# A change to a kernel

A Trainium2 kernel in raw Bass. Each change is traced through the code before it is run; then its result is given, and at the end why.

## The inputs

From the reference program:

~~~python
kernel_name = 'mk_flamingo_gated_d1_seqx_r8_4a3878'
~~~

The reference program's inputs, by name, type and shape:

~~~text
x: float32 [16, 128, 128]
ctx_1024: float32 [16, 128, 128]
g_xattn: float32 [1]
g_ffn: float32 [1]
L0_xattn_Wq: float32 [128, 128]
L0_xattn_bq: float32 [128]
L0_xattn_Wk: float32 [128, 128]
L0_xattn_bk: float32 [128]
L0_xattn_Wv: float32 [128, 128]
L0_xattn_bv: float32 [128]
L0_xattn_Wo: float32 [128, 128]
L0_xattn_bo: float32 [128]
L0_ffn_gate_w: float32 [128, 8]
L0_ffn_gate_b: float32 [8]
L0_ffn_w1: float32 [8, 128, 512]
L0_ffn_b1: float32 [8, 512]
L0_ffn_w2: float32 [8, 512, 128]
L0_ffn_b2: float32 [8, 128]
~~~

## The kernel

This version passes the check below. Parts that the changes do not touch are left out, as marked.

~~~python
import numpy as np
import concourse.bass as bass
from concourse import mybir
from contextlib import ExitStack
SEQS, QLEN, D = 16, 128, 128
HEADS, HD = 16, 8
EXPERTS, HID = 8, 512
TOKENS = SEQS * QLEN
P = 128
CHUNK = 4
CT = CHUNK * QLEN
CHUNKS = SEQS // CHUNK
# ... lines 13 to 15 left out
HALVES = 2
ROWS = 64
RING = 2
NPART = 3
VW = HD + 1
VZ = 2 * VW
HC = HID // P
CAP = TOKENS + P
TILES = TOKENS // P + EXPERTS - 1
XW = D + EXPERTS
RW = 144
SCALE_AT, SHIFT_AT, TOKEN_AT = XW, XW + 1, XW + 2
# ... lines 28 to 36 stand in the diff
LATE_PACK = (("wo", D), ("wog", EXPERTS), ("gate_w", EXPERTS), ("centre", P), ("wo_rows", D), ("bo_col", 1),
             ("expert_no", EXPERTS), ("region", EXPERTS), ("upto", EXPERTS * EXPERTS), ("tiles_no", TILES),
             ("token_no", SEQS), ("row_no", 1), ("spare", RW))
HALF_PACK = (("identb", P), ("before", P))
ROW_PACK = (("bo", D), ("bog", EXPERTS), ("gate_b", EXPERTS), ("gates", 2))
TERM_PARTS = {"q": (0, 1, 2, 0, 1, 0), "k": (0, 0, 0, 1, 1, 2)}
def build(nc, io):
# ... lines 44 to 48 left out
    with ExitStack() as ctx:
        def sb(name, shape, dt=fp32):
            return ctx.enter_context(nc.sbuf_tensor(name, shape, dt))
        def sem(name):
            return ctx.enter_context(nc.semaphore(name))
# ... lines 54 to 56 left out
        def field(pack, fields, name, width=None):
            at = 0
# ... lines 59 to 65 left out
        (_, wog, gate_w, centre, wo_rows, bo_col, expert_no, region, upto, tiles_no, token_no, row_no, spare) = (
            field("late", LATE_PACK, n) for n, _ in LATE_PACK)
        upto = upto.rearrange("p (e f) -> p e f", e=EXPERTS)
        identb, before = (field("half", HALF_PACK, n) for n, _ in HALF_PACK)
        box = field("row", ROW_PACK, "bo", XW)
        _, bog, gate_b, gate_in = (field("row", ROW_PACK, n) for n, _ in ROW_PACK)
        gates = sb("gates", [P, 2])
        junk = sb("junk", [P, 1])
        onesb = sb("onesb", [P, P], bf16)
# ... lines 75 to 77 left out
        routed = sb("routed", [P, SEQS, RW])
# ... lines 79 to 96 left out
        oT = [sb(f"oT{u}", [P, HALVES, P]) for u in range(2)]
        rsum = sb("rsum", [P, PAIRS, 2])
        heads_out = sb("heads_out", [P, PAIRS, 2, HD])
        headsT = sb("headsT", [P, P])
# ... lines 101 to 108 stand in the diff
        count_i = sb("count_i", [P, EXPERTS], i32)
        full, ends, adjust, left, behind = (sb(n, [P, EXPERTS]) for n in ("full", "ends", "adjust", "left", "behind"))
        done = sb("done", [P, EXPERTS + 1])
# ... lines 112 to 118 left out
        tab = sb("tab", [1, 2 * TILES], i32)
        R, LOADS = 6, 12
# ... lines 121 to 134 left out
        pairs = [ctx.enter_context(nc.psum_tensor(f"pair{i}", [P, 2 * CT], fp32)) for i in range(3)]
        act_bank, dve_bank = (ctx.enter_context(nc.psum_tensor(f"bank{i}", [P, CT], fp32)) for i in (6, 7))
        bank = [pair[:, k * CT:(k + 1) * CT] for pair in pairs for k in range(2)]
        bank += [act_bank[:, :], dve_bank[:, :]]
        pv_out = act_bank[:, 0:HALVES * P].rearrange("p (t q) -> p t q", t=HALVES)
        heads_turned = act_bank[:, 256:384]
        max_turned = act_bank[0:4 * PAIRS, 384:384 + P // 2].bitcast(bf16)
# ... lines 142 to 148 stand in the diff
        s_cin = [sem(f"ctx_{c}_loaded") for c in range(CHUNKS)]
        s_slots = [sem(f"other_slots_{c}_filled") for c in range(CHUNKS)]
        s_clear = {n: sem(f"{n}_stack_cleared") for n in "kq"}
# ... lines 152 to 166 left out
        s_s2, s_exp, s_pv, s_ot, s_ott = (sem(n) for n in (
            "shifted_halves_ready", "probs_halves_ready", "pv_done", "pv_evacuated", "pv_transposed"))
        s_rs, s_norm, s_ht, s_htc, s_wo, s_x1 = (sem(n) for n in (
            "sums_inverted", "heads_normalised", "heads_transposed", "headsT_ready", "output_projected", "x1_ready"))
        s_st2, s_ag2, s_veps2, s_rstd2 = (sem(n) for n in ("x1_stats_ready", "x1_moments_ready", "x1_veps_ready", "x1_rstd_ready"))
        s_shift, s_gexp, s_oh, s_rank, s_routed = (sem(n) for n in (
            "gate_logits_shifted", "gate_exp_ready", "choice_ready", "ranks_ready", "row_places_ready"))
        s_scat, s_scat_last = sem("first_rows_scattered"), sem("last_rows_scattered")
        s_base = sem("next_group_bases_ready")
# ... lines 176 to 184 left out
        class Order:
            def __init__(self, eng, s):
                self.eng, self.sem, self.n, self.at = eng, s, 0, {}
# ... lines 188 to 190 left out
            def mark(self, ins, what):
                self.n += 1
                ins.then_inc(self.sem, 1)
                self.at[what] = self.n
            def need(self, what):
                self.eng.wait_ge(self.sem, self.at[what])
# ... lines 197 to 209 left out
        ROUTE, PLACE = {9: 0, 13: 1}, {11: 0}
# ... lines 211 to 225 left out
        home = {use: k % 3 for k, use in enumerate(uses)}
        ahead = {use: uses[k - 3] if k >= 3 else ("start", k, 0) for k, use in enumerate(uses)}
        for k, s in enumerate(range(SEQS - LAG_S2, SEQS)):
            for t, last in enumerate((("score", SEQS - 1, 0), ("shifted", SEQS - LAG_S2 - 1, 1))):
                home["shifted", s, t] = home[last]
                ahead["shifted", s, t] = ("shifted", s - 1, t) if k else last
        spare_pair = home["score", SEQS - 1, 1]
# ... lines 233 to 239 stand in the diff
                return bank[{"k": (0, 3), "q": (2, 5)}[n][c]]
            return bank[2 * home[n, c, 0]]
        def turned_bank(c):
            return bank[(1, 4)[c]] if c < 2 else bank[2 * home["k", c, 0] + 1]
# ... lines 244 to 250 stand in the diff
            return bank[5 + (t - EARLY + 1) % 2][:, 0:D]
        block = ctx.enter_context(nc.Block())
        @block.sync
        def _(sp):
            def load_x(c):
                sp.dma_start(x[:, chunk(c), 0:D], io["x"][:, chunk(c), :]).then_inc(s_xin[c], 16)
            def load_ctx(c):
                sp.dma_start(ctxT[:, c * CT:(c + 1) * CT], io["ctxT"][:, c * CT:(c + 1) * CT]).then_inc(s_cin[c], 16)
            def slots(c):
                zeros = io["zeros"].to_broadcast([2 * HD, PAIRS * CT])
                for n, slot, source in (("k", 6, io["minus"]), ("k", 7, zeros), ("q", 6, zeros), ("q", 7, zeros)):
                    sp.dma_start(stack[n][slot:P:SLOTS, c].rearrange("r g t -> r (g t)"), source).then_inc(s_slots[c], 16)
            def fill(n, c, k):
                if k == 0:
                    sp.wait_ge(s_high[n], c + 1)
                elif k == 1 and c == 0:
                    sp.wait_ge(s_mid[n], 1)
                else:
                    sp.wait_ge(s_low[n], c + 1)
                for s in range(TERMS):
                    if TERM_PARTS[n][s] == k:
                        sp.dma_start(stack[n][s:P:SLOTS, c], part[n][c % RING][:, k, :]).then_inc(s_stack[n][c], 16)
# ... lines 273 to 280 left out
            sp.wait_ge(s_clear["k"], 1)
            sp.dma_start(kst[6:P:32, 0].rearrange("r g t -> r (g t)"), io["minus"][0:2 * HD:4, :]).then_inc(s_slots[0], 16)
            sp.wait_ge(s_clear["q"], 1)
# ... lines 284 to 289 left out
            def padding():
                sp.dma_start(b2g[:, :, :].rearrange("p e d -> p (e d)"), io["b2"].to_broadcast([P, EXPERTS * D])).then_inc(s_b2, 16)
                sp.wait_ge(s_late, 16)
                fronts = rows_dram[0:EXPERTS * CAP, :].rearrange("(e r) w -> r e w", r=CAP)[0:P]
                sp.dma_start(fronts, spare.unsqueeze(1).to_broadcast([P, EXPERTS, RW])).then_inc(s_spare, 16)
                sp.dma_start(rows_dram[EXPERTS * CAP:EXPERTS * CAP + P, :], spare).then_inc(s_spare, 16)
# ... lines 296 to 298 left out
            for m in range(ACT_ROWS, SEQS):
                c, u = seq_of(m)
                sp.wait_ge(s_mtc, m + 1)
                sp.dma_start(qst[6:P:32, c, :, u], nmaxT[m % 2][:, :]).then_inc(s_mrow[m % 4], 16)
                if m in later:
                    later[m]()
# ... lines 305 to 323 stand in the diff
            order = Order(pool, s_pool)
            G = nc.gpsimd
            order.after(G.memset(power[:, :], -0.5))
# ... lines 327 to 330 left out
            def powers(c):
# ... lines 332 to 336 left out
                G.tensor_tensor(std[:, chunk(c)], veps[:, chunk(c)], rstd[:, chunk(c)], ALU.mult).then_inc(s_shift1, 1)
            def normalise(c):
                wait(pool, s_xt, c - RING + 1)
                for b in range(CHUNK):
                    at = c * CHUNK + b
                    ins = G.tensor_scalar(xn[c % RING][:, b, :], x[:, at, 0:D], rstd[:, at:at + 1], shift[:, at:at + 1],
                                          ALU.mult, ALU.add)
                ins.then_inc(s_xn["pool"], 1)
# ... lines 345 to 351 left out
            def add_bias(c):
# ... lines 353 to 357 left out
                G.tensor_tensor(x[:, chunk(c), :], x[:, chunk(c), :], box.unsqueeze(1).to_broadcast([P, CHUNK, XW]), ALU.add)\
                 .then_inc(s_xb, 1)
            def powers2(g):
                pool.wait_ge(s_veps2, g + 1)
# ... lines 362 to 370 stand in the diff
                order.after(G.tensor_copy(nmax[n % 2][:, :, 0, :], smax[n % 2][:, :, :]))
                G.tensor_tensor(nmax[n % 2][:, :, 1, :], smax[n % 2][:, :, :], nmax[n % 2][:, :, 0, :], ALU.subtract)\
                 .then_inc(s_nm, 1)
            def gate_b2():
                pool.wait_ge(s_b2, 16)
                G.tensor_scalar(b2g[:, :, :].rearrange("p e d -> p (e d)"), b2g[:, :, :].rearrange("p e d -> p (e d)"),
                                gates[:, 1:2], 0.0, ALU.mult, ALU.add).then_inc(s_b2g, 1)
# ... lines 378 to 409 left out
            powers2(1)
            split_max(13)
            scatter((0, 1))
# ... lines 413 to 422 stand in the diff
                if t == EARLY:
                    pool.wait_ge(s_again, 1)
                pool.wait_ge(s_tile[t % LOADS], 16 * (t // LOADS + 1))
                G.tensor_tensor(token[:, t:t + 1], rows[t][:, TOKEN_AT:TOKEN_AT + 1].bitcast(i32), again[:, t:t + 1], ALU.add)\
# ... lines 427 to 436 left out
        def _(act):
            A = nc.scalar.activation
            act.dma_start(packs["first"][:, :], io["first"]).then_inc(s_first, 16)
# ... lines 440 to 444 left out
            act.dma_start(packs["row"][:, :], io["row"].to_broadcast([P, packs["row"].shape[1]])).then_inc(s_row, 16)
# ... lines 446 to 460 left out
            def values(c):
                act.wait_ge(s_v, c + 1)
                for r in range(2):
                    at = r * (VZ + VW)
                    ins = A(vall[:, chunk(c), :, at:at + HD].rearrange("p b j d -> p (b j) d"),
# ... lines 466 to 493 left out
            def gate_exp(g):
                act.wait_ge(s_shift, g + 1)
                A(escore[:, group(g), :], shifted[:, group(g), :], ACT.Exp).then_inc(s_gexp, 1)
# ... lines 497 to 504 left out
            def copy_heads(h, turned=heads_turned):
                wait(act, s_wo, h)
# ... lines 507 to 546 left out
            act.wait_ge(s_pv, 14)
            copy_sums(13)
# ... lines 549 to 556 stand in the diff
            act.wait_ge(s_ht, 14)
            copy_heads(13, late_heads)
# ... lines 559 to 567 left out
            def scale_rows(t):
                act.wait_ge(s_tile[t % LOADS], 16 * (t // LOADS + 1))
                wait(act, s_tt, t - R + 1)
                A(scaled[t % R], rows[t][:, 0:D], ACT.Identity, bias=rows[t][:, SHIFT_AT:SHIFT_AT + 1],
                  scale=rows[t][:, SCALE_AT:SCALE_AT + 1]).then_inc(s_z, 1)
            def turn_rows(t):
                act.wait_ge(s_tt, t + 1)
                wait(act, s_up, t - R + 1)
                A(rowsT[t % R], bank[0][:, 0:P], ACT.Copy).then_inc(s_ttc, 1)
            def relu(t):
                act.wait_ge(s_up, t + 1)
                wait(act, s_down, t - R + 1)
                for c in range(HC if t < EARLY else HC - 1):
                    ins = A(hidT[t % R][:, c, :], bank[1 + t % 2][:, c * P:(c + 1) * P], ACT.Relu,
                            bias=w1cur[t % R][:, HID + c:HID + c + 1])
                ins.then_inc(s_ra, 1)
            act.wait_ge(s_taba, 1)
# ... lines 585 to 592 stand in the diff
                    scale_rows(t + 1)
                if t < TILES:
# ... lines 595 to 600 left out
        def _(dve):
            order = Order(dve, s_chain)
            V = nc.vector
# ... lines 604 to 610 stand in the diff
            V.memset(routed[:, :, SCALE_AT:RW], 0.0)
            def first_stats(c):
                dve.wait_ge(s_xin[c], 16)
                for b in range(c * CHUNK, (c + 1) * CHUNK):
                    ins = V.bn_stats(stats[:, b, :], x[:, b, 0:D])
                order.after(ins)
                for b in range(c * CHUNK, (c + 1) * CHUNK):
                    ins = V.bn_aggr(mv[:, b, :], stats[:, b, :])
                order.after(ins)
                V.tensor_scalar(veps[:, chunk(c)], mv[:, chunk(c), 1], EPS, None, ALU.add).then_inc(s_veps, 1)
            def take_rest(n, c):
                dve.wait_ge(s_high[n], c + 1)
                wait(dve, s_low[n], c - RING + 1)
                V.scalar_tensor_tensor(out=rest[n][c % RING][:, :], in0=front_bank(n, c), scalar=bk if n == "k" else bq,
                                       in1=part[n][c % RING][:, 0, :], op0=ALU.add, op1=ALU.subtract).then_inc(s_rest[n], 1)
            def low_part(n):
                dve.wait_ge(s_mid[n], 1)
                V.tensor_tensor(part[n][0][:, 2, :], rest[n][0][:, :], part[n][0][:, 1, :], ALU.subtract).then_inc(s_low[n], 1)
            def x_gate(c, where):
                V.tensor_tensor(x[:, chunk(c), D:XW], where.rearrange("p (t e) -> p t e", e=EXPERTS),
                                std[:, chunk(c)].unsqueeze(2).to_broadcast([P, CHUNK, EXPERTS]), ALU.mult).then_inc(s_xg, 1)
            first_stats(0)
            dve.wait_ge(s_rstd, 1)
            for b in range(CHUNK - 1):
                ins = V.tensor_scalar(xn[0][:, b, :], x[:, b, 0:D], mv[:, b, 0:1], rstd[:, b:b + 1], ALU.subtract, ALU.mult)
            ins.then_inc(s_xn["dve"], 1)
# ... lines 637 to 640 left out
            V.tensor_copy(gwc[:, :], bank[7][:, 0:EXPERTS]).then_inc(s_gwc, 1)
# ... lines 642 to 649 left out
            def first_gates():
# ... lines 651 to 653 left out
                V.tensor_copy(bog, bank[7][:, 16:24]).then_inc(s_wog, 1)
# ... lines 655 to 659 left out
            def maxima(q, t):
                if t == 0:
                    wait(dve, s_nm, q - 1)
                dve.wait_ge(s_s1, HALVES * q + t + 1)
# ... lines 664 to 666 left out
            def moments(j):
                dve.wait_ge(s_x1, j + 1)
                V.bn_stats(stats2[:, j, :], routed[:, j, 0:D]).then_inc(s_st2, 1)
            def gather_moments(j):
# ... lines 671 to 683 stand in the diff
                order.mark(V.tensor_tensor(logit[:, of, :], routed[:, of, D:XW], wide(rstd2[:, of]), ALU.mult), "logit")
# ... lines 685 to 714 stand in the diff
                order.need("apart")
                order.mark(V.scalar_tensor_tensor(out=lead[:, of], in0=escore[:, of, 1], scalar=0.0, in1=apart[:, of],
                                                  op0=ALU.is_gt, op1=ALU.mult), "lead")
# ... lines 718 to 728 stand in the diff
                V.reduce_sum(esum[:, of], escore[:, of, :], axis=AX.X)
                V.scalar_tensor_tensor(out=w_a[:, of], in0=lead[:, of], scalar=0.0, in1=escore[:, of, 1],
                                       op0=ALU.is_gt, op1=ALU.mult)
                order.mark(V.scalar_tensor_tensor(out=w_b[:, of], in0=lead[:, of], scalar=0.0, in1=escore[:, of, 0],
                                                  op0=ALU.is_le, op1=ALU.mult), "sums")
            def invert_sums(g):
                of = group(g)
                order.need("sums")
                V.reciprocal(erec[:, of], esum[:, of])
                order.mark(V.tensor_tensor(weight[:, of], w_a[:, of], w_b[:, of], ALU.add), "weight")
            def weigh_rows(g):
                of = group(g)
                order.need("weight")
                order.mark(V.tensor_tensor(weight[:, of], weight[:, of], erec[:, of], ALU.mult), "weight")
            def scale_rows(g):
                of = group(g)
                order.need("weight")
                order.mark(V.tensor_tensor(routed[:, of, SCALE_AT], weight[:, of], rstd2[:, of], ALU.mult), "scale")
            def shift_rows(g):
                of = group(g)
# ... lines 749 to 781 stand in the diff
                order.mark(V.reduce_sum(place[:, of], hit[:, of, :], axis=AX.X), "place")
            def round_places(g):
# ... lines 784 to 794 stand in the diff
                order.after(V.tensor_tensor(tab8[:, :, :], upto, of_each.unsqueeze(1).to_broadcast(E88), ALU.mult))
                order.after(V.reduce_sum(ends[:, :], tab8[:, :, :], axis=AX.X))
                order.after(V.tensor_tensor(past[:, 0:tiles, :], ends[:, :].unsqueeze(1).to_broadcast(shape),
                                            tiles_no[:, 0:tiles].unsqueeze(2).to_broadcast(shape), ALU.is_le))
                order.after(V.reduce_sum(tile_e[:, 0:tiles], past[:, 0:tiles, :], axis=AX.X))
                if tiles == LATE:
                    V.tensor_tensor(past_limit[:, :, :], past[:, :, :], limit_step[:, :].unsqueeze(1).to_broadcast(shape), ALU.mult)
                order.after(V.tensor_tensor(past[:, 0:tiles, :], past[:, 0:tiles, :],
# ... lines 803 to 810 stand in the diff
            def count_full():
                order.need("count")
                order.mark(V.tensor_copy(full[:, :], count_i[:, :]), "full")
# ... lines 814 to 839 left out
                order.mark(V.tensor_scalar(tab[:, 0:EARLY], tile_e[0:1, 0:EARLY], float(EXPERTS - 1), None, ALU.min), "tab")
            def write_starts():
# ... lines 842 to 844 left out
                V.tensor_tensor(tab[:, TILES:TILES + EARLY], tile_at[0:1, 0:EARLY], tile_r[0:1, 0:EARLY], ALU.add).then_inc(s_taba, 1)
# ... lines 846 to 851 left out
            def late_table():
# ... lines 853 to 867 left out
                V.tensor_tensor(tab[:, TILES + EARLY:2 * TILES], tile_r[0:1, :], tile_end[0:1, :], ALU.min).then_inc(s_tabb, 1)
                order.after(V.tensor_tensor(tile_at[:, :], tile_r[:, :], tile_end[:, :], ALU.subtract))
                V.tensor_scalar(again[:, EARLY:TILES], tile_at[:, :], row_no, float(TOKENS), ALU.is_gt, ALU.mult).then_inc(s_again, 1)
            def weighted_heads(v):
                V.reciprocal(rsum[:, :, :], turned[:, :, :, HD]).then_inc(s_rs, 1)
                dve.wait_ge(s_rs, v + 1)
                wait(dve, s_ht, v)
                V.tensor_tensor(heads_out[:, :, :, :], turned[:, :, :, 0:HD],
                                rsum[:, :, :].unsqueeze(3).to_broadcast([P, PAIRS, 2, HD]), ALU.mult).then_inc(s_norm, 1)
            def add_x(h, projected=projected):
                dve.wait_ge(s_xb, h // CHUNK + 1)
                V.scalar_tensor_tensor(out=routed[:, h, 0:XW], in0=projected, scalar=gates[:, 0:1], in1=x[:, h, :],
                                       op0=ALU.mult, op1=ALU.add).then_inc(s_x1, 1)
            for n in range(SEQS):
                q, m, s, v, h = items(n)
                g0, g1, g2, g3 = (ROUTE.get(n - k) for k in range(4))
# ... lines 884 to 905 left out
                if n == 0:
                    first_gates()
# ... lines 908 to 914 stand in the diff
                    round_places(g3)
                if j >= 0 and g0 is None:
# ... lines 917 to 924 stand in the diff
                    continue
                if n in FRONT_K:
# ... lines 927 to 931 left out
                if h is not None:
                    dve.wait_ge(s_wo, h + 1)
                if n in FRONT_G:
                    dve.wait_ge(s_xgp, FRONT_G[n] - 1)
                if n in PLACE:
                    dve.wait_ge(s_rank, PLACE[n] + 1)
# ... lines 938 to 943 left out
                if g0 is not None:
                    sort_logits(g0)
                if g1 is not None:
                    take_lead(g1)
# ... lines 948 to 1011 stand in the diff
            dve.wait_ge(s_wo, 15)
            add_x(14, late_projected)
            mark_past()
            moments(14)
# ... lines 1016 to 1021 stand in the diff
            write_experts()
            moments(SEQS - 1)
# ... lines 1024 to 1034 stand in the diff
            def copy_w1(t, e):
                wait(dve, s_up, t - R + 1)
                wait(dve, s_ra, t - R + 1)
# ... lines 1038 to 1042 left out
            def relu(t):
# ... lines 1044 to 1046 left out
                V.tensor_scalar(hidT[t % R][:, c, :], bank[3 + t % 2][:, 0:P], w1cur[t % R][:, HID + c:HID + c + 1], 0.0,
                                ALU.add, ALU.max).then_inc(s_rv, 1)
            def add_out(t):
                dve.wait_ge(s_down, max(t + 1, EARLY - 1))
                dve.wait_ge(s_xb2, t + 1)
                V.scalar_tensor_tensor(out=result[t], in0=out_place(t), scalar=gates[:, 1:2], in1=result[t],
                                       op0=ALU.mult, op1=ALU.add).then_inc(s_res, 1)
            dve.wait_ge(s_tabb, 1)
            dve.wait_ge(s_b2g, 1)
            dve.wait_ge(s_w1, EARLY)
# ... lines 1057 to 1073 left out
        def _(pe):
            M, T = nc.tensor.matmul, nc.tensor.transpose
# ... lines 1076 to 1078 left out
            def turn_x(c):
                for t in range(CHUNK):
                    ins = T(turned_bank(c)[:, t * P:(t + 1) * P], xn[c % RING][:, t, :], ident)
# ... lines 1082 to 1085 left out
            def project_v(c):
                for b in range(CHUNK):
                    at = c * CHUNK + b
                    ins = M(value_bank(c)[:, b * D:(b + 1) * D], ctxT[:, at * QLEN:(at + 1) * QLEN], wv, start=True, stop=True)
                ins.then_inc(s_v, 1)
            def gate_of_x(c, where):
                for b in range(CHUNK):
                    ins = M(where[:, b * EXPERTS:(b + 1) * EXPERTS], xnT[c % RING][:, tok(b)], gate_w, start=True, stop=True)
                return ins
            def keep_warm(times, where=bank[5]):
                for k in range(times):
                    M(where, onesb[:, :], onesb[:, 0:1].to_broadcast([P, CT]), start=True, stop=True)
# ... lines 1098 to 1122 left out
            def pair_free(use):
                kind, k, t = ahead[use]
                if kind == "score":
                    pe.wait_ge(s_mx, HALVES * k + t + 1)
                elif kind == "shifted":
                    pe.wait_ge(s_exp, HALVES * k + t + 1)
# ... lines 1129 to 1143 left out
            def scores(q, t):
# ... lines 1145 to 1151 left out
                for g in range(CHUNK * t, CHUNK * (t + 1)):
                    for hp in range(2):
                        at = CT * hp + P * (g % CHUNK)
                        ins = M(out[:, at:at + P], qst[rows64(hp), c, g, u], kst[rows64(hp), c, g, u], start=True, stop=True)
                ins.then_inc(s_s1, 1)
            def shifted_scores(s, t):
                c, u = seq_of(s)
                if t == 0:
                    pe.wait_ge(s_mrow[s % 4], 16 * (s // 4 + 1))
                pair_free(("shifted", s, t))
                out = pairs[home["shifted", s, t]]
                for g in range(CHUNK * t, CHUNK * (t + 1)):
                    for hp in range(2):
# ... lines 1165 to 1176 stand in the diff
                pe.wait_ge(s_vc, v // CHUNK + 1)
                for half in range(HALVES):
                    for r in range(2):
                        for j in range(CHUNK):
                            ins = M(pv_out[32 * j:32 * j + VZ, half, :], vall[:, v, CHUNK * half + j, VZ * r:VZ * (r + 1)],
                                    probs[v % 2][:, half, r, j, :], start=r == 0, stop=r == 1)
                ins.then_inc(s_pv, 1)
# ... lines 1184 to 1186 left out
            def turn_heads(h, out=heads_turned):
                pe.wait_ge(s_norm, h + 1)
                T(out, heads_out[:, :, :, :].rearrange("p j r d -> p (j r d)"), ident).then_inc(s_ht, 1)
            def turn_sums(v):
                pe.wait_ge(s_ot, v + 1)
                for half in range(HALVES):
                    ins = T(pv_turned[:, half * P:(half + 1) * P], oT[v % 2][:, half, :], ident)
                ins.then_inc(s_ott, 1)
            def project_out(h, out=projected):
                pe.wait_ge(s_htc, h + 1)
                M(out, headsT[:, :], wox, start=True, stop=True).then_inc(s_wo, 1)
            for n in range(SEQS):
# ... lines 1199 to 1217 left out
                if n == 0:
                    pe.wait_ge(s_vc, 1)
                    project_v(1)
                    gate_of_x(1, bank[7][:, 96:128]).then_inc(s_gox, 1)
# ... lines 1222 to 1233 left out
                if v is not None or h is not None or n in FRONT_G or n in PLACE:
                    pe.wait_ge(s_vc, 2)
                    wait(pe, s_norm, n - LAG_PV)
                    wait(pe, s_x1, n - LAG_HT)
                    wait(pe, s_xg, len([k for k in FRONT_G if k < n]) + 2)
                    wait(pe, s_base, len([k for k in PLACE if k < n]))
# ... lines 1240 to 1244 left out
                    gate_of_x(FRONT_G[n], gate_x).then_inc(s_xgp, 1)
                if n in PLACE:
                    rank(PLACE[n])
# ... lines 1248 to 1266 stand in the diff
            turn_heads(12, late_heads)
            turn_sums(13)
# ... lines 1269 to 1282 stand in the diff
            pe.wait_ge(s_htc, 14)
            turn_heads(14, late_heads)
            pe.wait_ge(s_norm, 15)
            turn_sums(15)
            pe.wait_ge(s_x1, 14)
            project_out(14, late_projected)
            pe.wait_ge(s_htc, 15)
            turn_heads(15, late_heads)
            pe.wait_ge(s_x1, 15)
# ... lines 1292 to 1300 stand in the diff
                pe.wait_ge(s_z, t + 1)
                wait(pe, s_ttc, t)
                T(bank[0][:, 0:P], scaled[t % R], ident).then_inc(s_tt, 1)
            def up(t):
# ... lines 1305 to 1307 left out
                wait(pe, s_rv, t - 1 - EARLY)
                for c in range(HC):
                    out = bank[1 + t % 2][:, c * P:(c + 1) * P] if t < EARLY or c < HC - 1 else bank[3 + t % 2][:, 0:P]
                    ins = M(out, w1cur[t % R][:, c * P:(c + 1) * P], rowsT[t % R], start=True, stop=True)
                ins.then_inc(s_up, 1)
            def down(t):
# ... lines 1314 to 1316 left out
                if t >= EARLY:
                    pe.wait_ge(s_res, t - 1)
                    pe.wait_ge(s_rv, t - EARLY + 1)
                pe.wait_ge(s_ra, t + 1)
                for c in range(HC):
                    ins = M(out_place(t), hidT[t % R][:, c, :], wexp[:, ds(e, 1), c * D:(c + 1) * D].rearrange("p a d -> p (a d)"),
                            start=c == 0, stop=c == HC - 1)
                ins.then_inc(s_down, 1)
# ... lines 1325 to 1331 left out
def kernel(x, ctx_1024, g_xattn, g_ffn, L0_xattn_Wq, L0_xattn_bq, L0_xattn_Wk, L0_xattn_bk, L0_xattn_Wv, L0_xattn_bv,
# ... lines 1333 to 1347 left out
    values = {
# ... lines 1349 to 1355 left out
        "expert_no": np.tile(e.astype(f), (P, 1)), "region": np.tile((e * CAP + P).astype(f), (P, 1)),
# ... lines 1357 to 1379 left out
~~~

## The check

Each version is built for the chip and then run in the instruction-level simulator with its race detector on. The run must end, and the outputs must be finite and agree with the reference within bounds. A version can fail by a data race, a semaphore race, a deadlock, NaN or inf, wrong values, a read of memory that it has not written, or a refusal by the build. The simulator fills memory that was never written with NaN and refuses most reads of bytes that still belong to an earlier tile. The race detector takes semaphore waits and drains, with what follows from them, as order. Queue order serves between TensorE's matmuls and transposes, except in the row-tile case below; on another engine it does not order a compute instruction's write after an earlier compute instruction's read, whatever the distance. It also counts as data races, when nothing orders them, two engines on one PSUM bank and 32-partition quadrant, reads included; two matmuls from different row tiles of one tiling mode into one bank and quadrant; and two Pool instructions in which different Q7 cores both read or both write the same 16 partitions, the cores being counted from each operand's start partition. A wait on an engine's compute instruction covers its earlier compute instructions. Most reads of SBUF or PSUM bytes last written under another tensor's name are refused, padding included.

## Change 1, to the kernel above

~~~diff
--- before.py
+++ after.py
@@ -28,9 +28,12 @@
 WROW = HID + HC * D + HC
 WARM = 10
 EPS = 1e-5
-GROUP = CHUNK
-GROUPS = SEQS // GROUP
-EARLY = -(-((SEQS - GROUP) * QLEN - EXPERTS * (P - 1)) // P)
+STARTS = (0, 4, 8, 12, 15, 16)
+GROUPS = len(STARTS) - 1
+GROUP = max(b - a for a, b in zip(STARTS, STARTS[1:]))
+FIRST = 3
+ROUTED = STARTS[FIRST]
+EARLY = -(-(ROUTED * QLEN - EXPERTS * (P - 1)) // P)
 LATE = TILES - EARLY
 FIRST_PACK = (("wk", D), ("bk", 1), ("wq", D), ("bq", 1), ("ident", P), ("bv", 1))
 VALUE_PACK = (("wv", D),)
@@ -101,8 +104,7 @@
         E3 = [P, SEQS, EXPERTS]
         logit, top, shifted, escore, hit = (sb(n, E3) for n in ("logit", "top", "shifted", "escore", "hit"))
         found = sb("found", E3, u32)
-        best2 = sb("best2", [P, SEQS, 2])
-        chosenb = [sb(f"chosenb{g}", [P, GROUP + 1, EXPERTS], bf16) for g in range(GROUPS)]
+        chosenb = [sb(f"chosenb{g}", [P, STARTS[g + 1] - STARTS[g] + 1, EXPERTS], bf16) for g in range(GROUPS)]
         apart, lead, pickno, esum, erec, w_a, w_b, weight, place = (
             sb(n, [P, SEQS]) for n in ("apart", "lead", "pickno", "esum", "erec", "w_a", "w_b", "weight", "place"))
         rowpos = sb("rowpos", [P, SEQS], u32)
@@ -142,7 +144,7 @@
         pv_turned = dve_bank[:, 0:HALVES * P]
         projected = dve_bank[:, 256:256 + XW]
         gate_x = dve_bank[:, 392:392 + CHUNK * EXPERTS]
-        ranks = dve_bank[:, 424:424 + (GROUP + 1) * EXPERTS].rearrange("p (t e) -> p t e", e=EXPERTS)
+        rank_bank = dve_bank[:, 424:424 + (GROUP + 1) * EXPERTS]
         s_first, s_wv, s_row, s_half, s_late, s_b2 = (
             sem(f"{n}_loaded") for n in ("first_pack", "value_pack", "row_pack", "half_pack", "late_pack", "b2_rows"))
         s_xin = [sem(f"x_{c}_loaded") for c in range(CHUNKS)]
@@ -233,7 +235,9 @@
         assert sorted({home["shifted", SEQS - 1, 0], home["shifted", SEQS - 1, 1], spare_pair}) == [0, 1, 2]
         late_turned, late_projected = bank[2 * spare_pair], bank[2 * spare_pair + 1][:, 0:XW]
         late_sums = bank[2 * home["shifted", SEQS - 1, 0]][:, 0:HALVES * P].rearrange("p (t q) -> p t q", t=HALVES)
-        late_ranks = bank[2 * home["shifted", SEQS - 1, 0] + 1][:, 0:(GROUP + 1) * EXPERTS].rearrange("p (t e) -> p t e", e=EXPERTS)
+        spare_ranks = bank[2 * spare_pair + 1][:, 0:(GROUP + 1) * EXPERTS]
+        def ranks_in(where, g):
+            return where[:, 0:(size(g) + 1) * EXPERTS].rearrange("p (t e) -> p t e", e=EXPERTS)
         late_heads, late_max = late_turned[:, 0:P], late_turned[0:4 * PAIRS, P:P + P // 2].bitcast(bf16)
         def front_bank(n, c):
             if c < 2:
@@ -244,7 +248,11 @@
         def value_bank(c):
             return bank[6] if c < 2 else bank[2 * home["q", c, 0] + 1]
         def group(g):
-            return slice(g * GROUP, (g + 1) * GROUP)
+            return slice(STARTS[g], STARTS[g + 1])
+        def size(g):
+            return STARTS[g + 1] - STARTS[g]
+        def group_of(t):
+            return sum(t >= at for at in STARTS[1:])
         def out_place(t):
             if t < EARLY - 1:
                 return bank[6][:, t * D:(t + 1) * D]
@@ -305,19 +313,26 @@
                 if m >= SEQS - EXPERTS:
                     e = m - (SEQS - EXPERTS)
                     sp.dma_start(wexp[:, e, :], io["wexp"][e * P:(e + 1) * P, :]).then_inc(s_wexp, 16)
-            def load_tile(t):
-                first = sp.value_load(tab[0:1, TILES + t:TILES + t + 1], min_val=0, max_val=EXPERTS * CAP)
+            def first_row(t):
+                return sp.value_load(tab[0:1, TILES + t:TILES + t + 1], min_val=0, max_val=EXPERTS * CAP)
+            def load_tile(t, first):
                 wait(sp, s_z, t - LOADS + 1)
                 sp.dma_start(rows[t], rows_dram[ds(first, P), :]).then_inc(s_tile[t % LOADS], 16)
             sp.wait_ge(s_taba, 1)
-            sp.wait_ge(s_scat, 16 * (SEQS - GROUP))
-            for t in range(EARLY):
-                load_tile(t)
+            at = [first_row(t) for t in range(2)]
+            sp.wait_ge(s_scat, 16 * ROUTED)
+            for t in range(2):
+                load_tile(t, at[t])
+            for t in range(2, EARLY):
+                load_tile(t, first_row(t))
             sp.wait_ge(s_tabb, 1)
+            at = [first_row(t) for t in range(EARLY, EARLY + 2)]
             sp.wait_ge(s_spare, 32)
-            sp.wait_ge(s_scat_last, 16 * GROUP)
-            for t in range(EARLY, TILES):
-                load_tile(t)
+            sp.wait_ge(s_scat_last, 16 * (SEQS - ROUTED))
+            for t in range(EARLY, EARLY + 2):
+                load_tile(t, at[t - EARLY])
+            for t in range(EARLY + 2, TILES):
+                load_tile(t, first_row(t))
             sp.wait_ge(s_out, 16 * TILES)
         @block.gpsimd
         def _(pool):
@@ -362,9 +377,9 @@
                 G.tensor_tensor(rstd2[:, group(g)], veps2[:, group(g)], power[:, group(g)], ALU.pow).then_inc(s_rstd2, 1)
             def scatter(seqs):
                 for t in seqs:
-                    pool.wait_ge(s_routed, t // GROUP + 1)
+                    pool.wait_ge(s_routed, group_of(t) + 1)
                     pool.indirect_dma_start(rows_dram, bass.IndirectOffsetOnAxis(ap=rowpos[:, t:t + 1], axis=0),
-                                            routed[:, t, :], None).then_inc(s_scat if t < SEQS - GROUP else s_scat_last, 16)
+                                            routed[:, t, :], None).then_inc(s_scat if t < ROUTED else s_scat_last, 16)
             def split_max(n):
                 pool.wait_ge(s_mx, HALVES * (n + 1))
                 wait(pool, s_mt, n - 1)
@@ -413,10 +428,11 @@
             split_max(14)
             scatter((2,))
             split_max(15)
-            scatter((3,))
+            scatter((3, 4))
             powers2(2)
-            scatter((4, 5, 6, 7, 8, 9, 10, 11))
+            scatter((5, 6, 7, 8, 9, 10, 11))
             powers2(3)
+            powers2(4)
             scatter((12, 13, 14, 15))
             last_token = pool.to_reg(TOKENS - 1)
             def find_tokens(t):
@@ -549,8 +565,8 @@
             act.wait_ge(s_ht, 13)
             copy_heads(12, late_heads)
             exponent(14, 1)
+            gate_exp(2)
             exponent(15, 0)
-            gate_exp(2)
             exponent(15, 1)
             act.wait_ge(s_pv, 15)
             copy_sums(14)
@@ -585,8 +601,8 @@
             act.wait_ge(s_wexp, 16 * EXPERTS)
             for t in range(EARLY):
                 copy_w1(t)
-                if t == 1:
-                    gate_exp(GROUPS - 1)
+                if FIRST + t < GROUPS:
+                    gate_exp(FIRST + t)
             scale_rows(0)
             for t in range(TILES + 1):
                 if t + 1 < TILES and t + 1 != EARLY:
@@ -604,7 +620,7 @@
             V.memset(onesb[:, :], 1.0).then_inc(s_ones, 1)
             V.memset(qst[:, 0].rearrange("p g t -> p (g t)").bitcast(fp32), 0.0).then_inc(s_clear["q"], 1)
             for g in range(GROUPS):
-                V.memset(chosenb[g][:, GROUP, :], 0.0)
+                V.memset(chosenb[g][:, size(g), :], 0.0)
             V.memset(done[:, EXPERTS:EXPERTS + 1], 0.0)
             V.memset(again[:, 0:EARLY], 0)
             V.memset(limit[:, EXPERTS:EXPERTS + 1], float(EXPERTS * CAP + P))
@@ -671,13 +687,12 @@
                 dve.wait_ge(s_st2, j + 1)
                 V.bn_aggr(mv2[:, j, :], stats2[:, j, :]).then_inc(s_ag2, 1)
             def second_veps(g):
-                dve.wait_ge(s_ag2, GROUP * (g + 1))
+                dve.wait_ge(s_ag2, STARTS[g + 1])
                 V.tensor_scalar(veps2[:, group(g)], mv2[:, group(g), 1], EPS, None, ALU.add).then_inc(s_veps2, 1)
-            GE = [P, GROUP, EXPERTS]
             def wide(a):
-                return a.unsqueeze(2).to_broadcast(GE)
-            def all_rows(a):
-                return a.unsqueeze(1).to_broadcast(GE)
+                return a.unsqueeze(2).to_broadcast([P, a.shape[1], EXPERTS])
+            def all_rows(a, g):
+                return a.unsqueeze(1).to_broadcast([P, size(g), EXPERTS])
             def scale_logits(g):
                 dve.wait_ge(s_rstd2, g + 1)
                 of = group(g)
@@ -685,30 +700,26 @@
             def bias_logits(g):
                 of = group(g)
                 order.need("logit")
-                order.mark(V.tensor_tensor(logit[:, of, :], logit[:, of, :], all_rows(gate_b), ALU.add), "logit")
+                order.mark(V.tensor_tensor(logit[:, of, :], logit[:, of, :], all_rows(gate_b, g), ALU.add), "logit")
             def sort_logits(g):
                 order.need("logit")
-                for t in range(g * GROUP, (g + 1) * GROUP):
+                for t in range(STARTS[g], STARTS[g + 1]):
                     ins = V.max(top[:, t, :], logit[:, t, :])
                 order.mark(ins, "top")
             def shift_logits(g):
                 of = group(g)
                 order.need("top")
-                V.tensor_tensor(shifted[:, of, :], top[:, of, :], top[:, of, 0:1].to_broadcast(GE), ALU.subtract)\
+                V.tensor_tensor(shifted[:, of, :], top[:, of, :], top[:, of, 0:1].to_broadcast([P, size(g), EXPERTS]), ALU.subtract)\
                  .then_inc(s_shift, 1)
             def find_experts(g):
                 order.need("top")
-                for t in range(g * GROUP, (g + 1) * GROUP):
+                for t in range(STARTS[g], STARTS[g + 1]):
                     ins = V.max_index(found[:, t, :], top[:, t, :], logit[:, t, :])
                 order.mark(ins, "found")
-            def take_best(g):
+            def how_far_apart(g):
                 of = group(g)
                 order.need("found")
-                order.mark(V.tensor_copy(best2[:, of, :], found[:, of, 0:2]), "best")
-            def how_far_apart(g):
-                of = group(g)
-                order.need("best")
-                order.mark(V.tensor_tensor(apart[:, of], best2[:, of, 1], best2[:, of, 0], ALU.subtract), "apart")
+                order.mark(V.tensor_tensor(apart[:, of], found[:, of, 1], found[:, of, 0], ALU.subtract), "apart")
             def take_lead(g):
                 of = group(g)
                 dve.wait_ge(s_gexp, g + 1)
@@ -718,11 +729,11 @@
             def pick_later(g):
                 of = group(g)
                 order.need("lead")
-                order.mark(V.scalar_tensor_tensor(out=pickno[:, of], in0=lead[:, of], scalar=0.0, in1=best2[:, of, 0],
+                order.mark(V.scalar_tensor_tensor(out=pickno[:, of], in0=lead[:, of], scalar=0.0, in1=found[:, of, 0],
                                                   op0=ALU.max, op1=ALU.add), "pick")
             def mark_choice(g):
                 order.need("pick")
-                V.tensor_tensor(chosenb[g][:, 0:GROUP, :], all_rows(expert_no), wide(pickno[:, group(g)]), ALU.is_equal)\
+                V.tensor_tensor(chosenb[g][:, 0:size(g), :], all_rows(expert_no, g), wide(pickno[:, group(g)]), ALU.is_equal)\
                  .then_inc(s_oh, 1)
             def sum_scores(g):
                 of = group(g)
@@ -749,33 +760,16 @@
                 order.need("scale")
                 V.scalar_tensor_tensor(out=routed[:, of, SHIFT_AT], in0=mv2[:, of, 0], scalar=-1.0, in1=routed[:, of, SCALE_AT],
                                        op0=ALU.mult, op1=ALU.mult)
-            def choose(g):
-                scale_logits(g)
-                bias_logits(g)
-                sort_logits(g)
-                shift_logits(g)
-                find_experts(g)
-                take_best(g)
-                how_far_apart(g)
-            def weigh(g):
-                take_lead(g)
-                pick_later(g)
-                mark_choice(g)
-                sum_scores(g)
-                invert_sums(g)
-                weigh_rows(g)
-                scale_rows(g)
-                shift_rows(g)
             def base(g):
                 return region if g == 0 else bases[:, g, :] if g < GROUPS else limit[:, 0:EXPERTS]
-            def add_bases(g, ranks=ranks):
-                of = group(g)
-                order.mark(V.tensor_tensor(hit[:, of, :], ranks[:, 0:GROUP, :], all_rows(base(g)), ALU.add), "hit")
-                V.tensor_tensor(base(g + 1), ranks[:, GROUP, :], base(g), ALU.add).then_inc(s_base, 1)
+            def add_bases(g, where=rank_bank):
+                of, ranks = group(g), ranks_in(where, g)
+                order.mark(V.tensor_tensor(hit[:, of, :], ranks[:, 0:size(g), :], all_rows(base(g), g), ALU.add), "hit")
+                V.tensor_tensor(base(g + 1), ranks[:, size(g), :], base(g), ALU.add).then_inc(s_base, 1)
             def keep_chosen(g):
                 of = group(g)
                 order.need("hit")
-                order.mark(V.tensor_tensor(hit[:, of, :], hit[:, of, :], chosenb[g][:, 0:GROUP, :], ALU.mult), "hit")
+                order.mark(V.tensor_tensor(hit[:, of, :], hit[:, of, :], chosenb[g][:, 0:size(g), :], ALU.mult), "hit")
             def sum_places(g):
                 of = group(g)
                 order.need("hit")
@@ -784,11 +778,6 @@
                 of = group(g)
                 order.need("place")
                 V.tensor_copy(rowpos[:, of], place[:, of]).then_inc(s_routed, 1)
-            def to_places(g):
-                add_bases(g)
-                keep_chosen(g)
-                sum_places(g)
-                round_places(g)
             E88 = [P, EXPERTS, EXPERTS]
             def past_ends(tiles, of_each):
                 shape = [P, tiles, EXPERTS]
@@ -803,8 +792,8 @@
                                             adjust[:, :].unsqueeze(1).to_broadcast(shape), ALU.mult))
                 order.after(V.reduce_sum(tile_r[:, 0:tiles], past[:, 0:tiles, :], axis=AX.X))
             def count_rows():
-                dve.wait_ge(s_base, GROUPS - 1)
-                order.mark(V.tensor_tensor(count_i[:, :], base(GROUPS - 1), region, ALU.subtract), "count")
+                dve.wait_ge(s_base, FIRST)
+                order.mark(V.tensor_tensor(count_i[:, :], base(FIRST), region, ALU.subtract), "count")
             def count_tiles():
                 order.need("count")
                 order.mark(V.tensor_scalar(count_i[:, :], count_i[:, :], 7, None, ALU.arith_shift_right), "count")
@@ -908,7 +897,7 @@
                 if g0 is not None:
                     scale_logits(g0)
                 if g1 is not None:
-                    take_best(g1)
+                    how_far_apart(g1)
                 if g2 is not None:
                     sum_scores(g2)
                 if g3 is not None:
@@ -917,8 +906,6 @@
                     gather_moments(j)
                 if g0 is not None:
                     bias_logits(g0)
-                if g1 is not None:
-                    how_far_apart(g1)
                 if g2 is not None:
                     invert_sums(g2)
                 if n == SEQS - 1:
@@ -948,64 +935,63 @@
                 if g2 is not None:
                     add_bases(g2)
                     weigh_rows(g2)
+            weigh_rows(1)
             dve.wait_ge(s_ott, 12)
+            weighted_heads(11)
+            scale_rows(1)
+            dve.wait_ge(s_rank, 2)
+            add_bases(1, spare_ranks)
+            shift_rows(1)
             dve.wait_ge(s_wo, 11)
-            weighted_heads(11)
             add_x(10)
-            weigh_rows(1)
+            keep_chosen(1)
             moments(10)
+            sum_places(1)
             gather_moments(10)
-            dve.wait_ge(s_rank, 2)
-            add_bases(1)
-            scale_rows(1)
+            round_places(1)
             dve.wait_ge(s_wo, 12)
             add_x(11, late_projected)
-            keep_chosen(1)
-            shift_rows(1)
             moments(11)
-            sum_places(1)
             gather_moments(11)
-            round_places(1)
             second_veps(2)
             dve.wait_ge(s_ott, 13)
             weighted_heads(12)
+            scale_logits(2)
+            bias_logits(2)
+            sort_logits(2)
+            shift_logits(2)
+            find_experts(2)
+            dve.wait_ge(s_wo, 13)
+            add_x(12, late_projected)
+            how_far_apart(2)
             dve.wait_ge(s_ott, 14)
             weighted_heads(13)
-            scale_logits(2)
-            dve.wait_ge(s_wo, 13)
-            add_x(12, late_projected)
-            bias_logits(2)
+            take_lead(2)
             moments(12)
-            sort_logits(2)
+            pick_later(2)
             gather_moments(12)
-            shift_logits(2)
-            find_experts(2)
-            take_best(2)
-            how_far_apart(2)
-            take_lead(2)
-            pick_later(2)
             mark_choice(2)
             sum_scores(2)
+            invert_sums(2)
+            weigh_rows(2)
             dve.wait_ge(s_rank, 3)
-            add_bases(2, late_ranks)
-            invert_sums(2)
+            add_bases(2)
+            scale_rows(2)
             keep_chosen(2)
-            weigh_rows(2)
             sum_places(2)
-            scale_rows(2)
             shift_rows(2)
+            count_rows()
             round_places(2)
             dve.wait_ge(s_ott, 15)
             weighted_heads(14)
-            count_rows()
+            count_tiles()
             dve.wait_ge(s_wo, 14)
             add_x(13, late_projected)
-            count_tiles()
+            count_full()
             moments(13)
-            count_full()
-            gather_moments(13)
             adjust_starts()
             spread_full()
+            gather_moments(13)
             dve.wait_ge(s_ott, 16)
             weighted_heads(15)
             sum_ends()
@@ -1016,6 +1002,7 @@
             number_experts()
             gather_moments(14)
             step_past()
+            second_veps(3)
             sum_steps()
             dve.wait_ge(s_wo, 16)
             add_x(15, late_projected)
@@ -1024,11 +1011,45 @@
             write_starts()
             gather_moments(SEQS - 1)
             second_veps(GROUPS - 1)
-            choose(GROUPS - 1)
+            scale_logits(3)
+            bias_logits(3)
+            sort_logits(3)
+            shift_logits(3)
+            scale_logits(4)
+            find_experts(3)
+            bias_logits(4)
+            how_far_apart(3)
+            sort_logits(4)
+            shift_logits(4)
+            find_experts(4)
+            take_lead(3)
+            how_far_apart(4)
+            pick_later(3)
+            sum_scores(3)
+            mark_choice(3)
+            take_lead(4)
+            invert_sums(3)
+            pick_later(4)
+            weigh_rows(3)
+            mark_choice(4)
+            scale_rows(3)
+            sum_scores(4)
+            shift_rows(3)
+            dve.wait_ge(s_rank, 4)
+            add_bases(3)
+            invert_sums(4)
+            keep_chosen(3)
+            weigh_rows(4)
+            sum_places(3)
+            scale_rows(4)
+            round_places(3)
+            dve.wait_ge(s_rank, 5)
+            add_bases(4, spare_ranks)
+            shift_rows(4)
+            keep_chosen(4)
+            sum_places(4)
+            round_places(4)
             early_done()
-            weigh(GROUPS - 1)
-            dve.wait_ge(s_rank, GROUPS)
-            to_places(GROUPS - 1)
             late_table()
             def expert_of(t):
                 return dve.value_load(tab[0:1, t:t + 1], min_val=0, max_val=EXPERTS - 1)
@@ -1165,12 +1186,13 @@
                         at = CT * hp + P * (g % CHUNK)
                         ins = M(out[:, at:at + P], kst[rows64(hp), c, g, u], qst[rows64(hp), c, g, u], start=True, stop=True)
                 ins.then_inc(s_s2, 1)
-            def rank(g, ranks=ranks):
+            def rank(g, where=rank_bank):
                 pe.wait_ge(s_oh, g + 1)
+                ranks, last = ranks_in(where, g), size(g)
                 M(ranks, before, chosenb[g][:, :, :], start=True, stop=False)
-                for b in range(GROUP):
-                    ins = M(ranks[:, b + 1:, :], onesb[:, :], chosenb[g][:, b:b + 1, :].to_broadcast([P, GROUP - b, EXPERTS]),
-                            start=False, stop=b == GROUP - 1)
+                for b in range(last):
+                    ins = M(ranks[:, b + 1:, :], onesb[:, :], chosenb[g][:, b:b + 1, :].to_broadcast([P, last - b, EXPERTS]),
+                            start=False, stop=b == last - 1)
                 ins.then_inc(s_rank, 1)
             def weigh_values(v, pv_out=pv_out):
                 pe.wait_ge(s_exp, HALVES * (v + 1))
@@ -1248,19 +1270,19 @@
             shifted_scores(13, 0)
             shifted_scores(13, 1)
             pe.wait_ge(s_mx, HALVES * SEQS)
+            rank(1, spare_ranks)
             turn_max(15, late_max)
             turn_heads(11, late_heads)
             pe.wait_ge(s_ot, 12)
             pe.wait_ge(s_mtc, 15)
             pe.wait_ge(s_htc, 11)
             weigh_values(12)
-            pe.wait_ge(s_norm, 12)
-            pe.wait_ge(s_x1, 11)
-            rank(1)
+            pe.wait_ge(s_base, 2)
             project_out(11, late_projected)
             shifted_scores(14, 0)
             shifted_scores(14, 1)
-            pe.wait_ge(s_base, 2)
+            pe.wait_ge(s_norm, 12)
+            pe.wait_ge(s_x1, 11)
             turn_sums(12)
             weigh_values(13)
             pe.wait_ge(s_mtc, 16)
@@ -1269,14 +1291,14 @@
             pe.wait_ge(s_x1, 12)
             project_out(12, late_projected)
             shifted_scores(15, 0)
+            shifted_scores(15, 1)
             turn_heads(13, late_heads)
-            shifted_scores(15, 1)
+            rank(2)
             pe.wait_ge(s_ot, 14)
             weigh_values(14)
-            pe.wait_ge(s_exp, HALVES * 15 + 1)
-            rank(2, late_ranks)
             weigh_values(15, late_sums)
             pe.wait_ge(s_norm, 14)
+            pe.wait_ge(s_base, 3)
             turn_sums(14)
             pe.wait_ge(s_x1, 13)
             project_out(13, late_projected)
@@ -1292,9 +1314,10 @@
             project_out(15, late_projected)
             pe.wait_ge(s_ot, 16)
             pe.wait_ge(s_veps2, GROUPS)
-            keep_warm(12, bank[2 * home["shifted", SEQS - 1, 0]])
+            keep_warm(6, bank[2 * home["shifted", SEQS - 1, 0]])
             pe.wait_ge(s_x1, SEQS)
-            rank(GROUPS - 1)
+            rank(3)
+            rank(4, spare_ranks)
             keep_warm(2, bank[2 * home["shifted", SEQS - 1, 0]])
             pe.wait_ge(s_wexp, 16 * EXPERTS)
             def turn_rows(t):
~~~

### Trace

1. Hunks, in order.
- Constants: STARTS = (0,4,8,12,15,16), GROUPS 5, GROUP 4, FIRST 3, ROUTED 12, EARLY from ROUTED.
- `best2` is dropped and `chosenb[g]` has size(g)+1 rows.
- `ranks` becomes `rank_bank` (bank 7, columns 424 to 463). `late_ranks` becomes `spare_ranks` (bank 2*spare_pair+1), with `ranks_in`, `size` and `group_of` added.
- SP reads two row registers ahead of the scatter waits, in each half.
- Pool: `group_of` waits, scatter 4 before `powers2(2)`, new `powers2(4)`.
- ACT: `gate_exp(2)` moves before `exponent(15, 0)`; `gate_exp(3)` and `gate_exp(4)` follow `copy_w1(0)` and `copy_w1(1)`.
- DVE: variable group shapes, `found` (u32) read directly, `count_rows` on base(FIRST), reordered tail, groups 3 and 4 interleaved, `early_done` later.
- PE: rank 1 to the spare bank, rank 2 to bank 7, rank 3 to bank 7, rank 4 to the spare bank. The waits move, and `keep_warm` drops to 6.

2. Constants. EARLY = ceil((12*128 - 8*127)/128) = ceil(520/128) = 5, the same as before from SEQS-GROUP = 12. `s_scat` receives t = 0..11, or 192 = 16*ROUTED. `s_scat_last` receives 4 scatters, or 64. Both counts agree.

3. Shapes. For g = 4, group is slice(15,16) and size is 1. `wide` gives [P,1,8], and `top[:, of, 0:1].to_broadcast([P,1,8])` is legal. In `rank(4)`, the first matmul writes [P,2,8]. The loop runs b = 0 only, into `ranks[:,1:]` with [P,1,8], and stop is set there. Row 1 gets 0 plus all-ones times the choice, which is the total. For g = 3, the trips b = 0,1,2 cover 3, 2 and 1 rows. Row `size(g)` is zeroed by the changed memset. Bank 7 columns end at 464 of 512.

4. Is u32 `found` legal in `tensor_tensor` subtract and as in1 of `scalar_tensor_tensor`? The Trainium skill states that the Vector engine converts integer operands to fp32, exact below 2^24. The indices are 0 to 7 and the outputs are fp32, so a difference of -7 survives. Both operands are in SBUF at dense partitions. `max_index` writes all eight columns before the `found` wait.

5. PE tail, rank 1. `pe.wait_ge(s_mx, 32)` covers the last DVE read of the spare pair (score 15, half 1). `rank(1, spare_ranks)` then waits s_oh 2. No post-loop line marks choice 1, so that mark precedes the tail, and s_oh 2 does not depend on it. DVE waits s_rank 2 and reads the spare bank. Meanwhile `turn_max(15)` and `turn_heads(11)` write bank 2*spare_pair, another bank. `project_out(11, late_projected)` shares the ranks' bank and comes after `pe.wait_ge(s_base, 2)`; that increment sits on the second `add_bases` instruction, so both reads are covered.

6. What do the moved waits s_norm 12 and s_x1 11 guard? They guard bank 7 for `turn_sums(12)`, which still follows them. The `shifted_scores(14)` calls now run earlier, but use `pair_free` and the non-spare pairs. In DVE, `weighted_heads(11)` precedes the s_rank 2 wait, so `turn_heads(11)` gets its s_norm 12.

7. Rank 2 in bank 7: can it meet the read of sums 13? `turn_heads(13)` just before it waits s_norm 14, the end of `weighted_heads(13)`. `turn_sums(14)` waits s_base 3. DVE reads `late_projected` in between, never bank 7. The removed `s_exp` wait served only the old rank place; `weigh_values(15, late_sums)` waits s_exp 32 itself.

8. Deadlock around group 2. `rank(2)` needs s_oh 3, hence s_gexp 3, hence `shift_logits(2)`, hence s_rstd2 3. Pool reaches `powers2(2)` after scatter 4, which needs s_routed 2 from `round_places(1)`. DVE does that before `second_veps(2)`. `round_places(1)` needs only s_rank 2 and s_wo 11. Then s_wo 12 needs s_base 2, already given. `gate_exp(2)` follows `exponent(14,1)`, whose scores PE issues before anything that waits on group 2. `shifted_scores(15,1)` needs s_exp 30, given before `gate_exp(2)`. DVE's s_wo 13 and s_ott 14 need `copy_heads(12)` and `copy_sums(13)`, both earlier on ACT. No cycle appears.

9. Interleaved marks. `need` waits for the latest mark of a name. `find_experts(3)` comes before sort 4, and `how_far_apart(3)` before `find_experts(4)`. `take_lead(3)` precedes the apart mark of 4, and `pick_later(3)` precedes lead 4. `sum_scores(3)` reads lead after `pick_later(3)` waited for it. `invert_sums(3)` precedes sums 4, and `shift_rows(3)` needs scale 3 before scale 4 is marked. `add_bases(4)` reads bases[:,4], written by `add_bases(3)` with only `s_base`. `sum_places(3)` waits on the later `keep_chosen(3)` mark, which covers it. `round_places(3)` follows `shift_rows(3)`, so scatters 12 to 14 see complete rows.

10. Counting. `count_rows` waits s_base 3 and reads base(3), the rows of sequences 0 to 11. `adjust_starts` now directly follows `count_full`; the `gather_moments(13)` that stood between waited only for `moments(13)`, issued before `count_full`, so it gave no needed order. The body of `adjust_starts` is left out, as are `early_done` and most of `late_table`.

11. Pool and SP. `powers2(3)` gets s_veps2 4 after s_ag2 15, `powers2(4)` gets 5. Scatter 12 waits s_routed 4 and scatter 15 waits 5. SP reads tab entries only after s_taba or s_tabb.

12. Ranks 3 and 4. PE has waited s_x1 16 and, in `turn_heads(15)`, s_norm 16, so both banks are free. After `rank(4)`, may the expert stage write the spare bank while `add_bases(4)` reads it? `scale_rows(0)` on ACT follows only `gate_exp(4)`, so early tiles can overlap. They write banks 0, 1, 2 and 6, and bank 5 for t = 4. The spare ranks lie in bank 1, 3 or 5 by `spare_pair`.

13. The list `uses` is left out. Scores 32, shifted 0 to 12 (if LAG_S2 is 3) 26, and fronts of chunks 2 and 3 four would make 62. With score (15,1) last, k = 61 gives pair 1, hence bank 3. That satisfies the assertion. Bank 3 is first written by `up(6)`, whose rows load after s_tabb, itself after `add_bases(4)` on DVE. That would close it; another list order could leave a bank race.

14. Weighing. No printed line shows a fault. The riskiest new access is the DVE read of `spare_ranks` by `add_bases(4)` against early expert matmuls. It closes by `sp.wait_ge(s_tabb, 1)` if the spare pair is pair 1, which the visible counts favour. The forecast is a pass, with a bank race as the main alternative.

Verdict before the run: it passes the check (chance of passing: 72 in 100).

### Result

The version failed with a data race.

~~~text
PsumBankConflict: PSUM bank conflict (core 0): DVE READ(bank7) and the earlier PE WRITE(bank7) both use PSUM bank 7, partitions 0-31, and nothing orders them: the earlier instruction is PE instruction #803 and engine DVE is only synchronized with PE instructions through #802.
Prior Instruction I-4021 :  PE Matmult wait:S[headsT_ready]>=11 out=[dt.float32@bank7_set+256:[[512, 128], [1, 136]]] in=[dt.float32@late_pack_set:[[665, 128], [1, 136]], dt.float32@headsT_set:[[128, 128], [1, 128]]] start_tensor_calc=True stop_tensor_calc=True tile_size=(128, 128) tile_position=(0, 0)  update:S[output_projected]++1
Current Instruction I-1923 : DVE Reciprocal wait:S[pv_transposed]>=12 out=[dt.float32@rsum_set:[[16, 128], [1, 16]]] in=[dt.float32@bank7_set+8:[[512, 128], [32, 8], [9, 2]]]  update:S[sums_inverted]++1
~~~

## Trying a fix

The message pairs PE instruction #803, the matmul of `project_out(10)` (it waits headsT_ready 11, writes bank 7 from column 256 and raises output_projected), with the reciprocal in `weighted_heads(11)`, which reads bank 7. The reciprocal's wait, pv_transposed 12, reaches only #802, so the matmul may run during the read. Disjoint columns do not help: the bank and quadrant are shared. Before the change, `dve.wait_ge(s_wo, 11)` stood between the s_ott 12 wait and `weighted_heads(11)`; the change moved it down to `add_x(10)`. A repair can make DVE wait for output_projected 11 before the first read. Putting the wait back supplies that and still serves `add_x(10)`. The other printed tail reads of bank 7 keep a norm, base or x1 wait before PE's next write there.

~~~diff
--- before.py
+++ after.py
@@ -938,4 +938,5 @@
             weigh_rows(1)
             dve.wait_ge(s_ott, 12)
+            dve.wait_ge(s_wo, 11)
             weighted_heads(11)
             scale_rows(1)
@@ -943,5 +944,4 @@
             add_bases(1, spare_ranks)
             shift_rows(1)
-            dve.wait_ge(s_wo, 11)
             add_x(10)
             keep_chosen(1)
~~~

With output_projected 11 awaited first, both bank 7 reads of `weighted_heads(11)` follow instruction #803. No cycle arises: `project_out(10)` needs only headsT_ready 11, which rests on heads 10, and it precedes `rank(1, spare_ranks)` on PE. No count changes. What remains is a hidden second fault: the spare bank against the early expert tiles, which rests on the left-out list `uses`, or the left-out bodies of `early_done` and `late_table`. A pass is more likely than not. Chance of passing: 82 in 100.

The patched version passed the check.

The pass confirms that the restored wait orders the reported pair. It cures the fault and gives up one line's move: `weighted_heads(11)` and what follows it again wait for projection 10. The patched version was not run on a chip. The forecast's "needs only headsT_ready 11" is too narrow: waits on `s_norm`, `s_x1`, `s_xg` and `s_base` stand earlier in PE's loop.

## Why change 1 failed

The rule that decides the case is on the Trainium skill's page "PSUM — Partial Sum Buffer": two engines on one bank and 32-partition quadrant at once collide, even at different addresses. Before the change, the s_wo 11 wait ahead of `weighted_heads(11)` kept both of its bank 7 reads behind the projection.

On trn2 such an overlap raises `PSUM_COLLISION` and colliding reads mostly return wrong data, so a run on a chip could go wrong whenever the two overlap (not run).

The trace in hindsight. No step tested the move of `dve.wait_ge(s_wo, 11)` behind `weighted_heads(11)`. Step 1 reduced it to "reordered tail". Step 6 looked at that very call, "`weighted_heads(11)` precedes the s_rank 2 wait", but only for deadlock. It did not ask whether s_ott 12 alone made bank 7 free for the read. The printed code gave the warning: `projected` and `pv_turned` both lie in `dve_bank`, the wait stood before the call in the old order, and the tail's first projection is `project_out(11, late_projected)`, so projection 10 was issued before the tail. That it comes after the transposes of sums 11 stands in left-out lines; the message shows it, since the wait for pv_transposed 12 reaches only #802.

Step 7's "DVE reads `late_projected` in between, never bank 7" is wrong on both counts. Between the s_norm 14 increment and the s_base 3 increment DVE reads no `late_projected`: `add_x(12, late_projected)` comes before `weighted_heads(13)` and `add_x(13, late_projected)` after `round_places(2)`. It does read bank 7 there, in `add_bases(2)`, behind the s_rank 3 wait. `rank(2)` is protected from the earlier reads in `weighted_heads(12)` and `weighted_heads(13)` by the s_norm 14 wait in `turn_heads(13)`.

Step 8's "needs only s_rank 2 and s_wo 11" omits `dve.wait_ge(s_ott, 12)`, which also stands before `round_places(1)`. Step 10's "`adjust_starts` now directly follows `count_full`" is false as well: `moments(13)` stands between them. Neither slip bears on the reported race.

The main alternative named, a race on the spare ranks in steps 12 to 14, is not the reported one. The patched version keeps those lines unchanged and passes, so the check found no race there.

To carry over. When a wait on a TensorE semaphore is moved past a VectorE or ScalarE access to PSUM, list every TensorE write into that bank and quadrant whose completion only that wait covered, even when its columns differ from those accessed.
